# A change to a kernel

A Trainium2 kernel in raw Bass. Each change is traced through the code before it is run; then its result is given, and at the end why.

## The inputs

From the reference program:

~~~python
kernel_name = 'mk_gnn_preln_d2_gnn_r8_99d4df'
~~~

The reference program's inputs, by name, type and shape:

~~~text
x: float32 [6250, 256]
src: int32 [206250]
dst: int32 [206250]
edge_type_8: int32 [206250]
L0_gnn_weight: float32 [8, 256, 256]
L0_gnn_bias: float32 [256]
L1_gnn_W: float32 [256, 256]
L1_gnn_b: float32 [256]
~~~

## The kernel

This version passes the check below. Parts that the changes do not touch are left out, as marked.

~~~python
import concourse.bass as bass
from concourse import mybir
from contextlib import ExitStack
# ... lines 4 to 9 stand in the diff
SPAN = 4
PAIR = 2
PAD_DST = 30000.0
PAD_NEXT = 31000.0
FAR = 64.0
GROUP = 4
EARLY_GROUPS = 6
STAGED_GROUPS = 3
FIRST_BATCHES = 4
MOVE_SLOTS = 5
# ... lines 20 to 26 stand in the diff
LOTS_PER_BANK = 2
NHOT = 8
WRAP = 3
# ... lines 30 to 32 left out
LEAD = 3
# ... lines 34 to 39 left out
PROJECT_AT = (3, 7)
# ... lines 41 to 51 left out
        self.ncol = self.kt * P * LOT
# ... lines 53 to 55 left out
        self.sets = -(-self.nsub // P)
# ... lines 57 to 65 left out
def program(nc, x, src, dst, etype, w0, b0, w1, b1, out):
    f32, bf16, i32, i16 = mybir.dt.float32, mybir.dt.bfloat16, mybir.dt.int32, mybir.dt.int16
    ALU, ACT, AX = mybir.AluOpType, mybir.ActivationFunctionType, mybir.AxisListType
    D = Dims(x.shape[0], src.shape[0], x.shape[1], w0.shape[0])
# ... lines 70 to 76 stand in the diff
    ends_d = nc.dram_tensor("ends_d", (2, D.ncol + SPAN), f32).ap()
    records = nc.dram_tensor("records", (D.ncol * P + (SPAN + 1) * P, 2), i16).ap()
    offs_d = nc.dram_tensor("offs_d", (KT, P), i32).ap()
    whole = ExitStack()
    with whole:
        def sb(name, shape, dt, ctx=whole):
            return ctx.enter_context(nc.sbuf_tensor(name, shape, dt))
        def sem(name, ctx=whole):
            return ctx.enter_context(nc.semaphore(name))
        ident = sb("ident", [P, P], f32)
        identb = sb("identb", [P, P], bf16)
        ones = sb("ones", [P, P], bf16)
        iota = sb("iota", [P, R * WIN], bf16)
        iota4 = sb("iota4", [P, P, SPAN], bf16)
        LE = LOT * P
        eps = sb("eps", [P, 1], f32)
        bias0 = sb("bias0", [1, DF], f32)
        w0t = sb("w0t", [P, R, NB, DF], f32)
        startp = sb("startp", [P, D.sets, SUB + 1], f32)
# ... lines 96 to 98 left out
        offr = sb("offr", [1, D.segs, 12], i32)
        dinv = sb("dinv", [P, T], f32)
        ps_slot = whole.enter_context(nc.psum_tensor("ps_slot", [P, 6, 512], f32))
# ... lines 102 to 108 stand in the diff
            S = {k: sem("p_" + k) for k in names}
# ... lines 110 to 116 stand in the diff
            unsorted = sb("unsorted", [P, KT, LE], bf16, pro)
            xres = sb("xres", [P, T, DF], f32, pro)
            ef012 = sb("ef012", [P, 3, KT, LE], f32, pro)
            ef = [ef012[:, i, :, :] for i in range(3)] + [sb("ef3", [P, KT, LE], f32, pro)[:, :, :]]
            inw, top = ef[3], er[1]
            KC = KT * LOT
            ends = sb("ends", [P, 2, KC], f32, pro)
            near = sb("near", [P, 2, KC], f32, pro)
# ... lines 125 to 137 stand in the diff
            nb = sb("nb", [P, T], f32, pro)
            full = E // (P * LE)
            rest_rows = (E - full * P * LE) // LE
# ... lines 141 to 147 left out
            def _(eng):
                eng.wait_ge(S["memx"], 2)
                eng.dma_start(xres[HALF:P, 0, :], x[0:HALF, :]).then_inc(s_x[0], 16)
# ... lines 151 to 157 left out
                def compare_ends():
                    eng.wait_ge(S["ends"], 1)
                    eng.wait_ge(S["padf"], 1)
                    eng.dma_start(ends_d[:, D.ncol:D.ncol + SPAN], padf[:, :]).then_inc(S["endw"], 16)
                    for i in range(2):
                        eng.dma_start(ends_d[i, 0:D.ncol].rearrange("(k p q) -> p k q", p=P, q=LOT),
                                      ends[:, i, :].rearrange("p (k q) -> p k q", q=LOT)).then_inc(S["endw"], 16)
                    eng.wait_ge(S["endw"], 48)
                    for i, (r, o) in enumerate(((1, 0), (0, 1))):
                        eng.dma_start(near[:, i, :], ends_d[r, o:o + D.ncol].rearrange("(p c) -> p c", p=P)).then_inc(S["near"], 16)
                def window_starts():
                    eng.wait_ge(S["rel"], 1)
                    eng.dma_start(offs_d, relT[:, :]).then_inc(S["offw"], 16)
                    eng.wait_ge(S["offw"], 16)
                    row = offs_d.rearrange("(o k) p -> o (k p)", o=1)[:, 0:D.segs * LOTS].rearrange("o (s j) -> o s j", j=LOTS)
                    eng.dma_start(offr[:, :, 0:LOTS], row).then_inc(S["offrd"], 16)
# ... lines 174 to 184 stand in the diff
            @block.scalar
            def _(eng):
                eng.wait_ge(S["padm"], 4)
                for a, r in zip((dst, src, etype), er[0:3]):
                    eng.dma_start(r[:, 0:full, :], a[0:full * P * LE].rearrange("(k p j) -> p k j", p=P, j=LE)).then_inc(S["ld_e"], 16)
                    o = full * P * LE
                    eng.dma_start(r[0:rest_rows, full, :], a[o:o + rest_rows * LE].rearrange("(p j) -> p j", j=LE)).then_inc(S["ld_e"], 16)
                    if rest:
                        o += rest_rows * LE
                        eng.dma_start(r[rest_rows:rest_rows + 1, full, 0:rest], a[o:o + rest].rearrange("(p j) -> p j", p=1)).then_inc(S["ld_e"], 16)
                o = P + full * P * LE
                eng.dma_start(er[3][:, 0:full, :], dst[P:o].rearrange("(k p j) -> p k j", p=P, j=LE)).then_inc(S["many"], 16)
                eng.dma_start(er[3][0:next_rows, full, :], dst[o:o + next_rows * LE].rearrange("(p j) -> p j", j=LE)).then_inc(S["many"], 16)
                o += next_rows * LE
                eng.dma_start(er[3][next_rows:next_rows + 1, full, 0:next_rest], dst[o:o + next_rest].rearrange("(p j) -> p j", p=1)).then_inc(S["many"], 16)
                eng.wait_ge(S["const"], 8)
                def store_records():
# ... lines 202 to 204 left out
                    eng.dma_start(records[D.ncol * P:(D.ncol + SPAN + 1) * P, :].rearrange("(c e) q -> c (e q)", c=SPAN + 1), padr[:, :]).then_inc(S["recw"], 16)
                def root(li):
                    a, b = XL[li]
                    eng.wait_ge(S["agg"], li + 1)
                    eng.activation(rs[:, a:b], mv[:, a:b, 1], ACT.Sqrt, bias=eps[:, :]).then_inc(S["sd"], 1)
                def first(li):
                    eng.wait_ge(S["nbias"], li + 1)
                    a, b = XL[li]
                    for t in range(a, b):
                        last = eng.activation(xres[:, t, :], xres[:, t, :], ACT.Relu, scale=rs[:, t:t + 1], bias=nb[:, t:t + 1])
                    last.then_inc(S["h32"], 1)
                def cast_edges():
                    eng.wait_ge(S["ld_e"], 16 * 3 * n_edma)
                    eng.activation(ef[3][:, :, :], er[0][:, :, :], ACT.Copy).then_inc(S["cast"], 1)
                    eng.activation(ef[0][:, :, :], er[1][:, :, :], ACT.Copy, bias=float(HALF)).then_inc(S["cast"], 1)
# ... lines 220 to 225 stand in the diff
                    k = i % KT
                    m = min(P, D.cols // LOT - k * P)
                    eng.activation(dest[:, k * LE:k * LE + m * LOT].rearrange("p (l q) -> p q l", q=LOT),
                                   ps_slot[:, i % 6, 0:LE].rearrange("p (q l) -> p q l", q=LOT)[:, :, 0:m], ACT.Copy).then_inc(S["acp"], 1)
# ... lines 230 to 235 stand in the diff
                        cast_edges()
                    if li == 5:
                        sum_unsorted()
                    if li == 4:
                        store_records()
                    if li == 6:
                        for i in range(KT):
                            copy_keys(i)
# ... lines 244 to 249 stand in the diff
                eng.memset(xres[:, 0, :], 0.0).then_inc(S["memx"], 1)
                eng.memset(xres[:, T - 1, :], 0.0).then_inc(S["memx"], 1)
                eng.memset(er[0][:, full, :], int(PAD_DST)).then_inc(S["padm"], 1)
                eng.memset(er[1][:, full, :], 0).then_inc(S["padm"], 1)
                eng.memset(er[2][:, full, :], 0).then_inc(S["padm"], 1)
                eng.memset(er[3][:, full, :], int(PAD_NEXT)).then_inc(S["padm"], 1)
                eng.iota(chunk_id[:, :], [[P, KT]], base=0, channel_multiplier=1).then_inc(S["const"], 1)
                eng.memset(ident[:, :], 0.0).then_inc(S["cnst0"], 1)
                eng.memset(identb[:, :], 0.0).then_inc(S["cnst0"], 1)
                eng.wait_ge(S["cnst0"], 2)
                for m in (ident, identb):
                    eng.affine_select(out=m[:, :], in_=m[:, :], compare_op=ALU.not_equal, fill=1.0, base=0,
                                      pattern=[[-1, P]], channel_multiplier=1).then_inc(S["const"], 1)
                eng.iota(iota[:, :], [[1, R * WIN]], base=0, channel_multiplier=0,
                         allow_small_or_imprecise_dtypes=True).then_inc(S["const"], 1)
                eng.iota(iota4[:, :, :], [[1, P], [0, SPAN]], base=-HALF, channel_multiplier=0,
                         allow_small_or_imprecise_dtypes=True).then_inc(S["const"], 1)
                eng.memset(ones[:, :], 1.0).then_inc(S["const"], 1)
                eng.memset(onec[:, :], 1.0)
                eng.memset(padr[:, :], int(PAD_DST))
                eng.memset(eps[:, :], 1e-5).then_inc(S["const"], 1)
                eng.iota(startp[:, :, :], [[SUB * P, D.sets], [1, SUB + 1]], base=-HALF, channel_multiplier=SUB,
                         allow_small_or_imprecise_dtypes=True).then_inc(S["const"], 1)
                eng.memset(padf[:, :], PAD_DST).then_inc(S["padf"], 1)
                eng.wait_ge(S["ld_e"], 16 * 3 * n_edma)
                for i in range(2):
                    eng.tensor_copy(rec[:, :, :, i], er[i][:, :, :]).then_inc(S["rec"], 1)
# ... lines 277 to 282 stand in the diff
                ne = [0]
                def step(ins):
                    ne[0] += 1
                    ins.then_inc(S["epse"], 1)
                    if ahead(ne[0]):
                        eng.wait_ge(S["epse"], ne[0])
                def edge_ends():
                    eng.wait_ge(S["const"], 1)
# ... lines 291 to 300 left out
                def edge_offsets():
                    step(eng.tensor_reduce(base, ends[:, 0, :].rearrange("p (k q) -> p k q", q=LOT), AX.X, ALU.min))
                    step(eng.tensor_tensor(rel, base, orig, ALU.subtract))
                    step(eng.tensor_scalar(rel, rel, 0.0, float(LIM), ALU.max, ALU.min))
                    step(eng.tensor_tensor(base, rel, orig, ALU.add))
# ... lines 306 to 312 stand in the diff
                    eng.tensor_scalar(top[:, :, :], er[0][:, :, :], 1, None, ALU.bitwise_or).then_inc(S["top"], 1)
                def stats(li):
                    a, b = XL[li]
                    n_x = (a == 0) + (min(b, FULLT + 1) > max(a, 1)) + (b == T)
                    eng.wait_ge(s_x[li], 16 * n_x)
                    for t in range(a, b):
                        last = eng.bn_stats(st6[:, t, :], xres[:, t, :])
                    last.then_inc(S["stat"], 1)
                    eng.wait_ge(S["stat"], li + 1)
                    for t in range(a, b):
                        last = eng.bn_aggr(mv[:, t, :], st6[:, t, :])
                    last.then_inc(S["agg"], 1)
                def scales(li):
                    a, b = XL[li]
                    eng.wait_ge(S["sd"], li + 1)
# ... lines 328 to 333 stand in the diff
                    eng.wait_ge(S["ecp"], 1)
                    eng.memset(small[:, 5, 0:1], 0.0).then_inc(S["rel"], 1)
# ... lines 336 to 344 stand in the diff
                    elif n == 3:
                        step(eng.tensor_reduce(nbad[:, 1:2], bad[:, :], AX.X, ALU.add))
                    elif n == 4:
                        eng.wait_ge(S["many"], 48)
                        eng.wait_ge(S["top"], 1)
                        step(eng.scalar_tensor_tensor(top[:, :, :], top[:, :, :], 0.0, er[3][:, :, :], ALU.add, ALU.is_ge, accum_out=nbad[:, 3:4]))
                    elif n == 5:
                        eng.wait_ge(S["unsorted"], 2)
                        step(eng.tensor_reduce(nbad[:, 4:5], nbad[:, 1:4], AX.X, ALU.add))
                    elif n == 6:
                        eng.tensor_tensor(cnt_in[:, :], nbad[:, 0:1], nbad[:, 4:5], ALU.subtract).then_inc(S["inw"], 1)
# ... lines 356 to 365 left out
                scales(4)
                pair_ends()
# ... lines 368 to 376 stand in the diff
            @block.tensor
            def _(eng):
                eng.wait_ge(S["const"], 8)
                eng.wait_ge(S["cast"], 2)
                n = 0
                for a in (0, 1):
                    for k in range(KT):
                        if ahead(n - 5):
                            eng.wait_ge(S["acp"], n - 5)
                        if n == KT:
                            eng.wait_ge(S["edge"], 1)
                        for q in range(LOT):
                            last = eng.transpose(ps_slot[:, n % 6, q * P:(q + 1) * P], ef[a][:, k, q * P:(q + 1) * P], ident[:, :])
                        last.then_inc(S["etp"], 1)
# ... lines 391 to 401 left out
        with nc.If(inside == E):
            both_layers(nc, D, dict(table0=table0, table1=table1, x=x, x1_d=x1_d, out=out, idxT=idxT, key=keyT,
                                    records=records, ends_d=ends_d, startp=startp, offr=offr, iota=iota, iota4=iota4, ident=ident,
                                    identb=identb, ones=ones, w0=w0, w0t=w0t, w1=w1, b1=b1, bias0=bias0,
# ... lines 406 to 409 left out
def finishing(nc, D, layer, V, ctx, path):
    f32, bf16 = mybir.dt.float32, mybir.dt.bfloat16
    ALU, ACT = mybir.AluOpType, mybir.ActivationFunctionType
    first = layer == 0
    R = D.rel if first else 1
    NB, DF, DF3, T = D.nb, D.d, 3 * D.d, D.tiles
    xres, ps_proj, dinv = V.get("xres"), V["ps_proj"], V["dinv"]
    def sb(name, shape, dt):
        return ctx.enter_context(nc.sbuf_tensor(f"{name}_{path}{layer}", shape, dt))
    def sem(name):
        return ctx.enter_context(nc.semaphore(f"{path}{layer}_{name}"))
# ... lines 421 to 427 left out
    h32 = sb("h32", [P, DF], f32)
    r1 = sb("r1", [P, DF], f32) if first else None
# ... lines 430 to 439 left out
    def tile_io(eng, t, n=None):
# ... lines 441 to 476 left out
    def finish_dve(eng, t, n=None):
# ... lines 478 to 500 left out
            eng.tensor_tensor(r1[:, :], h32[:, :], hs[:, 0:DF], ALU.subtract).then_inc(E["r1"], 1)
            eng.wait_ge(E["r1"], t + 1)
            eng.wait_ge(E["mid"], t + 1)
            eng.tensor_tensor(hs[:, 2 * DF:DF3], r1[:, :], hs[:, DF:2 * DF], ALU.subtract).then_inc(E["lo"], 1)
# ... lines 505 to 508 left out
    def scale(eng, t, n):
# ... lines 510 to 521 left out
    def project(eng, t, part, act_share=True):
# ... lines 523 to 528 left out
        if first:
            if part == 0:
                eng.matmul(ps_proj[:, 0:DF], V["onef"][:, :], V["bias0"][:, :], start=True, stop=False)
            for r in range(part * R // 2, (part + 1) * R // 2):
                for b in range(NB):
                    last = eng.matmul(ps_proj[:, 0:DF], tile_in[:, b, r, :], V["w0t"][:, r, b, :], start=False,
                                      stop=(r == R - 1 and b == NB - 1))
        else:
            last = eng.matmul(ps_proj[:, 0:DF], tile_in[:, part, 0, :], V["w1s"][:, part, :],
# ... lines 538 to 542 left out
class Plan:
    def __init__(self, D):
# ... lines 545 to 548 left out
        self.win = {}
# ... lines 550 to 566 left out
        for n, b in self.turn_at.items():
            self.turn_win[b] = min(w for m, ws in self.win.items() if m + LEAD > n for w in ws)
        stored = [end * LOTS + 18 for _, end in D.batch]
# ... lines 570 to 572 left out
        started = set()
        self.moved = None
        pe, n, half = 0.0, 0, 0
# ... lines 576 to 582 stand in the diff
            while (half or todo) and pe + 1.2 <= limit and len(self.pieces.get(n, ())) < (2 if n < self.tail else 4):
                if n < self.counts_end and (n in self.pieces or n - 1 in self.pieces):
                    break
# ... lines 586 to 612 left out
        early = sum(len(self.pieces[n]) for n in self.pieces if n < self.counts_end)
        self.bank = [0 if i < early else (i - early) % 4 for i in range(len(order))]
        self.before = [max([j for j in range(i) if self.bank[j] == self.bank[i]], default=None) for i in range(len(order))]
# ... lines 616 to 640 left out
    def place_counts(self):
        self.count_buf, self.count_before, self.count_turn = [], [], []
        last = {}
# ... lines 644 to 653 left out
    def choose(self, D, n, todo, counted, stored):
# ... lines 655 to 664 left out
        return min(ready, key=lambda u: (u[1] != now, u[1], u[0]))
def both_layers(nc, D, V):
    f32, bf16, i16, i32 = mybir.dt.float32, mybir.dt.bfloat16, mybir.dt.int16, mybir.dt.int32
    ALU, ACT, AX = mybir.AluOpType, mybir.ActivationFunctionType, mybir.AxisListType
    f32r = mybir.dt.float32r
    R, NB, DF, DF3, T, SEGS = D.rel, D.nb, D.d, 3 * D.d, D.tiles, D.segs
# ... lines 671 to 676 stand in the diff
    HW = P // HALVES
    HSUB = HW // SUB
    GC = GROUP * P
    PL = Plan(D)
    idxT, iota, iota4, ident, identb, dinv, ps_slot, ps_proj, ps_aux = (
        V[k] for k in ("idxT", "iota", "iota4", "ident", "identb", "dinv", "ps_slot", "ps_proj", "ps_aux"))
    table1, x1_d = V["table1"], V["x1_d"]
    sums_d = nc.dram_tensor("sums_d", (P, NB, EARLY_GROUPS * GC), f32).ap()
    degrees_d = nc.dram_tensor("degrees_d", (D.sets * P, SUB), f32).ap()
    counts_d = nc.dram_tensor("counts_d", (T * HALVES, P, T * HW), bf16).ap()
# ... lines 687 to 689 left out
    with ExitStack() as ctx:
        def sb(name, shape, dt):
            return ctx.enter_context(nc.sbuf_tensor(f"{name}_f", shape, dt))
# ... lines 693 to 702 stand in the diff
        mv = sb("mv", [P, 2], f32)
# ... lines 704 to 717 stand in the diff
        less = keys[:, SPAN * P:3 * SPAN * P]
        kl_w = less.rearrange("p (s e) -> p s e", s=2 * SPAN)
# ... lines 720 to 723 left out
        hots = sb("hots", [P, NHOT * SPAN * (MW + P)], bf16)
        hot_m = hots[:, 0:NHOT * SPAN * MW].rearrange("p (a s m) -> p a s m", s=SPAN, m=MW)
# ... lines 726 to 732 left out
        sums_e = sb("sums_e", [P, NB, EARLY_GROUPS * GC], f32)
        early = sums_e[:, :, :].rearrange("p b c -> p (b c)")
        ends_all = early[:, 0:D.ncol]
        ends_less = early[:, D.ncol:D.ncol + D.ncol // 2].bitcast(bf16)
        w_half = R // 2 * NB * DF
# ... lines 738 to 743 stand in the diff
        sums_h = hots[:, 0:2 * NB * HC].bitcast(f32).rearrange("p (b c) -> p b c", b=NB)
        xin, zz, yy, hh = (acc_flat[:, a * DF:b * DF].rearrange("p (a d) -> p a d", d=DF)
# ... lines 746 to 752 left out
        numbers = ps_slot[:, IOTA_BANK, :].bitcast(bf16)
        lo_numbers = numbers[:, 0:SPAN * P].rearrange("p (l s) -> p l s", s=SPAN)
# ... lines 755 to 760 stand in the diff
        s_nt = sem("numbers_turned")
        s_nr = sem("number_rows")
# ... lines 763 to 771 left out
        s_rows = [sem(f"rows{k}") for k in range(RING0)]
        s_gap = sem("gap")
        s_oh = sem("onehot")
# ... lines 775 to 829 left out
        def lot_part(n):
            a = (n % LOTS) % LOTS_PER_BANK * NQ * WIN
            return ps_slot[:, fill_of(n) % LOT_BANKS, a:a + NQ * WIN]
# ... lines 833 to 837 left out
        def counts_stored(g):
            end = D.group[g][1]
            parts = 16 * sum(parts_of(t) for t in range(end))
# ... lines 841 to 870 left out
        def place(t):
            g, i = divmod(t, GROUP)
            home, a, _ = group_columns(g, True)
            return home, a + i * P
        def chain_slots(t):
            base = (t + 1) * LOTS + 9 if t < T - 2 else PL.nlot + 1 + 2 * (t - (T - 2))
            return base, base + 1, base + 2
        STAGE_A = {chain_slots(t)[0]: t for t in range(T)}
        STAGE_B = {chain_slots(t)[1]: t for t in range(T)}
        STAGE_C = {chain_slots(t)[2]: t for t in range(T)}
        turn_of = {w: b for b, w in PL.turn_win.items()}
# ... lines 882 to 888 stand in the diff
                    eng.wait_ge(s_kw, 2 * b)
                eng.wait_ge(s_first, b + 2)
                eng.indirect_dma_start(recs[:, :], None, V["records"],
                                       bass.IndirectOffsetOnAxis(ap=firstx[:, b:b + 1], axis=0)).then_inc(s_look[b % 2], 16)
            def fetch(b):
                eng.wait_ge(s_off, b + 1)
                for i in range(SPAN):
                    eng.indirect_dma_start(recs[:, i * 2 * P:(i + 1) * 2 * P], None, V["records"],
                                           bass.IndirectOffsetOnAxis(ap=record[:, i:i + 1], axis=0)).then_inc(s_rec, 16)
# ... lines 898 to 915 left out
        def _(eng):
# ... lines 917 to 1041 left out
        def _(eng):
# ... lines 1043 to 1084 left out
            def stage_b(t):
# ... lines 1086 to 1088 left out
                eng.activation(hs[:, t % 2, DF:DF2], x_home(t), ACT.Relu, scale=ab[:, 0:1], bias=ab[:, 1:2]).then_inc(E["h32"], 1)
                eng.wait_ge(E["h32"], t + 1)
                eng.activation(hs[:, t % 2, 0:DF].bitcast(f32r), hs[:, t % 2, DF:DF2], ACT.Copy).then_inc(E["hi"], 1)
            def widen(i):
# ... lines 1093 to 1099 left out
                eng.wait_ge(s_ab[PL.count_buf[u]], 16 * PL.count_turn[u])
                counts = counts_of(u)[:, :, t * HW:(t + 1) * HW]
                eng.activation(wide_of(i, u).rearrange("p (h c) -> p h c", c=HW), counts, ACT.Copy).then_inc(s_wide, 1)
# ... lines 1103 to 1116 stand in the diff
            def copy_numbers():
                eng.wait_ge(s_nt, 1)
                eng.activation(number_rows[:, 0:SPAN * P], turned_numbers[:, 0:SPAN * P], ACT.Copy).then_inc(s_nr, 1)
                eng.activation(number_rows[0:MW, SPAN * P:(SPAN + 1) * P], turned_numbers[0:MW, SPAN * P:(SPAN + 1) * P], ACT.Copy).then_inc(s_nr, 1)
# ... lines 1121 to 1160 left out
        def _(eng):
# ... lines 1162 to 1166 left out
            def accumulate(n, off):
                s, j = divmod(n, LOTS)
# ... lines 1169 to 1172 left out
                    eng.wait_ge(s_zero, 2)
                if n == LOTS:
                    eng.wait_ge(s_zero, WRAP + 1)
# ... lines 1176 to 1183 stand in the diff
                eng.wait_ge(s_xt[t % 2], 16 * (t // 2 + 1))
                eng.tensor_tensor(x_home(t), ps_proj[:, 0:DF], x_home(t), ALU.add).then_inc(E["x1"], 1)
                eng.wait_ge(E["x1"], t + 1)
# ... lines 1187 to 1189 left out
                eng.tensor_scalar(v2[:, 1:2], dinv[:, t:t + 1], 1.0, None, ALU.add)
                eng.bn_aggr(mv[:, :], st6[:, :]).then_inc(E["agg"], 1)
                eng.wait_ge(E["agg"], t + 1)
                eng.tensor_scalar(v2[:, 0:1], mv[:, 1:2], 1e-5, None, ALU.add).then_inc(E["v2"], 1)
# ... lines 1194 to 1203 left out
                eng.tensor_tensor(hs[:, t % 2, DF:DF2].bitcast(f32r), hs[:, t % 2, DF:DF2], hs[:, t % 2, 0:DF], ALU.subtract).then_inc(E["lo"], 1)
# ... lines 1205 to 1236 left out
            def window_keys(b, step):
                if step == 0:
# ... lines 1239 to 1242 left out
                    for i in range(SPAN):
                        last = eng.tensor_scalar(key_w[:, i, :], rec2[:, i, :, 0], V["startp"][:, b, PAIR * i:PAIR * i + 1], FAR, ALU.subtract, ALU.mult)
# ... lines 1245 to 1267 left out
            def add_dense(u, half):
                i = piece_no(u, half)
                first = PL.units[u][2]
# ... lines 1271 to 1314 left out
            off = None
            lots_added = 0
            for n in range(PL.slots):
                ended = n - 1
                if 0 <= ended < PL.nlot and ended + 1 == lots_until(fill_of(ended)):
                    for lot in range(lots_added, ended + 1):
                        s, j = divmod(lot, LOTS)
                        if j == 0:
                            off = starts(s)
# ... lines 1324 to 1350 left out
        def _(eng):
            def sum_lot(n):
                o = lot_part(n)
                k = n % RING0
                eng.wait_ge(s_rows[k], 16 * LOT * (n // RING0 + 1))
                eng.wait_ge(s_oh, n + 1)
                f = fill_of(n)
# ... lines 1358 to 1366 stand in the diff
                if part == 0:
                    if t == 0:
                        eng.wait_ge(s_wc, R)
                    eng.wait_ge(s_acc, min(t + 1, SEGS) * LOTS)
# ... lines 1371 to 1374 left out
                for r in range(part * R // 2, (part + 1) * R // 2):
                    for b in range(NB):
                        last = eng.matmul(ps_proj[:, 0:DF], acc[:, b * R + r, a:a + P], V["w0t"][:, r, b, :], start=False,
                                          stop=(r == R - 1 and b == NB - 1))
                if part == 1:
                    last.then_inc(s_proj, 1)
            def count(w):
# ... lines 1382 to 1387 left out
                for j in range(SPAN):
                    last = eng.matmul(o[:, j * MW:(j + 1) * MW], hot_lo[:, w % NHOT, :, j], hot_m[:, w % NHOT, j, :], start=True, stop=True)
                last.then_inc(s_cnt, 1)
            def turn_keys(b):
# ... lines 1392 to 1394 left out
                for k, of in enumerate((key_w, lo_w)):
                    for i in range(SPAN):
                        last = eng.transpose(turned(b)[:, (k * SPAN + i) * P:(k * SPAN + i + 1) * P], of[:, i, :], identb[:, :])
                last.then_inc(s_tp, 1)
            def dense(u, half):
                g, b, first, k = PL.units[u]
# ... lines 1401 to 1409 left out
                for t in range(m):
# ... lines 1411 to 1413 left out
                    for p in range(2):
                        last = eng.matmul(o, stash[:, k % 2, t, p * DF + half * P:p * DF + (half + 1) * P].bitcast(f32r), wide_of(w, u),
# ... lines 1416 to 1419 left out
            def project1(k):
# ... lines 1421 to 1430 left out
                for b in range(NB):
                    last = eng.matmul(o, home[:, b, a:a + P], w1s[:, b, :], start=(b == 0), stop=(b == NB - 1))
                last.then_inc(s_pj, 1)
            def turn_weights(r):
# ... lines 1435 to 1438 left out
                for ib in range(NB):
                    for ob in range(NB):
                        last = eng.transpose(weight_bank[r % 2][:, ib * DF + ob * P:ib * DF + (ob + 1) * P],
                                             w_raw[r * 2 // R][:, r % (R // 2), ob, ib * P:(ib + 1) * P], ident[:, :])
                last.then_inc(s_wt, 1)
            def turn_numbers():
# ... lines 1445 to 1451 stand in the diff
                eng.transpose(m_numbers, number_rows[0:MW, SPAN * P:(SPAN + 1) * P], identb[0:MW, 0:MW]).then_inc(s_np, 1)
            turn_numbers()
            for n in range(PL.slots):
                if n < PL.nlot:
                    sum_lot(n)
                if 1 <= n < R + 1:
                    turn_weights(n - 1)
                if n < PL.nlot and n >= LOTS and n % LOTS in PROJECT_AT:
# ... lines 1460 to 1472 left out
def aggregate_any(nc, D, layer, V):
    f32, bf16, i32 = mybir.dt.float32, mybir.dt.bfloat16, mybir.dt.int32
    ALU, AX = mybir.AluOpType, mybir.AxisListType
    first = layer == 0
    R = D.rel if first else 1
    NB, DF, DF3, T, E_, CH = D.nb, D.d, 3 * D.d, D.tiles, D.e, D.chunks
# ... lines 1479 to 1485 left out
    with ExitStack() as ctx:
        def sb(name, shape, dt):
            return ctx.enter_context(nc.sbuf_tensor(f"{name}_a{layer}", shape, dt))
        def sem(name):
            return ctx.enter_context(nc.semaphore(f"a{layer}_{name}"))
        xres = sb("xres", [P, T, DF], f32) if first else None
# ... lines 1492 to 1494 left out
        w_raw = sb("w_raw", [P, R, NB, DF], f32) if first else None
        F = finishing(nc, D, layer, dict(V, xres=xres, onef=onef, w1s=w1s, bias1=bias1), ctx, "g")
# ... lines 1497 to 1499 left out
        drow, trow = sb("drow", [P, P], i32), sb("trow", [P, P], i32)
        dcol, tcol = sb("dcol", [P, 1], i32), sb("tcol", [P, 1], i32)
# ... lines 1502 to 1508 stand in the diff
        s_c = sem("const")
        s_ch = sem("chain")
        s_zero, s_copy = sem("zero"), sem("copy")
        s_ld, s_idx, s_kidx, s_row, s_old = sem("ld"), sem("idx"), sem("kidx"), sem("row"), sem("old")
        s_vals, s_mm, s_new, s_put = sem("vals"), sem("mm"), sem("new"), sem("put")
# ... lines 1514 to 1520 stand in the diff
                body(c)
        def tiles(body, eng):
# ... lines 1523 to 1526 left out
        with nc.Block() as block:
            @block.gpsimd
            def _(eng):
                if first:
                    eng.memset(xres[:, 0, :], 0.0).then_inc(s_xz, 1)
                    eng.memset(xres[:, T - 1, :], 0.0).then_inc(s_xz, 1)
# ... lines 1533 to 1556 left out
            def _(eng):
# ... lines 1558 to 1578 left out
                def body(c):
# ... lines 1580 to 1584 left out
                    for a, row, col in ((dst_p, drow, dcol), (typ_p, trow, tcol)):
                        part = a[bass.ds(c * P, P)]
# ... lines 1587 to 1591 left out
            def _(eng):
                n = [0]
                def step(ins, at=0):
                    n[0] += 1
                    ins.then_inc(s_ch, 1)
                    if ahead(at + n[0]):
                        eng.wait_ge(s_ch, at + n[0])
# ... lines 1599 to 1607 left out
                def body(c):
                    n[0] = 0
                    at = SETUP + c * STEPS
                    if ahead(16 * c):
                        eng.wait_ge(s_row, 16 * c)
                    eng.tensor_scalar(idx[:, :], idxT[:, bass.ds(c, 1)], 1.0, None, ALU.mult).then_inc(s_idx, 1)
# ... lines 1614 to 1621 left out
                    eng.tensor_scalar(kidx[:, :], kcol[:, :], float(HALF * R), None, ALU.add).then_inc(s_kidx, 1)
                    step(eng.tensor_scalar(same[:, :], krow[:, :], kcol[:, :], None, ALU.is_equal), at)
                    step(eng.tensor_tensor(dup[:, :], same[:, :], tri[:, :], ALU.mult), at)
                    step(eng.tensor_reduce(ndup[:, :], dup[:, :], AX.X, ALU.add), at)
                    step(eng.tensor_scalar(ndup[:, :], ndup[:, :], 1.0, 4e6, ALU.min, ALU.mult), at)
# ... lines 1627 to 1637 stand in the diff
                    eng.wait_ge(s_mm, c + 1)
                    eng.tensor_tensor(old[:, :], ps_aux[:, 0:SW], old[:, :], ALU.add).then_inc(s_new, 1)
                chunks(body, eng)
            @block.scalar
            def _(eng):
                if first:
                    for r in range(R):
                        eng.wait_ge(s_wt, r + 1)
                        eng.activation(V["w0t"][:, r, :, :].rearrange("p b o -> p (b o)"), ps_slot[:, r % 4, 0:NB * DF],
                                       mybir.ActivationFunctionType.Copy).then_inc(s_wc, 1)
            @block.tensor
            def _(eng):
                if first:
                    eng.wait_ge(s_wraw, 16)
                    for r in range(R):
                        if r >= 4:
                            eng.wait_ge(s_wc, r - 3)
                        for ib in range(NB):
                            for ob in range(NB):
                                last = eng.transpose(ps_slot[:, r % 4, ib * DF + ob * P:ib * DF + (ob + 1) * P],
# ... lines 1658 to 1663 left out
        with nc.Block() as block:
            @block.sync
            def _(eng):
# ... lines 1667 to 1679 left out
            def _(eng):
                def body(t):
                    if ahead(CH + 1 + t):
                        eng.wait_ge(s_new, CH + 1 + t)
                    for i in range(R * NB):
                        r, b = divmod(i, NB)
                        last = eng.transpose(ps_slot[:, i // 4, (i % 4) * P:(i % 4 + 1) * P], big[:, r, b * P:(b + 1) * P], ident[:, :])
# ... lines 1687 to 1691 left out
            def _(eng):
                tiles(lambda t: F["finish_act"](eng, t), eng)
            @block.vector
            def _(eng):
                eng.sem_inc(s_free, 1)
                def body(t):
# ... lines 1698 to 1711 left out
                    for q in range(-(-R // per)):
                        m = min(per, R - q * per)
                        last = eng.tensor_copy(tin[:, q * per:q * per + m, :, :],
# ... lines 1715 to 1736 left out
~~~

## The check

Each version is built for the chip and then run in the instruction-level simulator with its race detector on. The run must end, and the outputs must be finite and agree with the reference within bounds. A version can fail by a data race, a semaphore race, a deadlock, NaN or inf, wrong values, a read of memory that it has not written, or a refusal by the build. The simulator fills memory that was never written with NaN and refuses most reads of bytes that still belong to an earlier tile.

## Change 1, to the kernel above

~~~diff
--- before.py
+++ after.py
@@ -4,6 +4,8 @@
 P = 128
 LOT = 3
 WIN = 16
+REACH = ((0, 8), (0, 16), (6, 16))
+ORDER = (1, 0, 2)
 HALF = 64
 LOTS = 11
 SUB = 8
@@ -20,7 +22,8 @@
 BATCH = 5
 BATCHES = (5, 5, 5, 5, 5, 5, 5, 5, 3, 2, 2, 3)
 HALVES = 2
-RING0 = 7
+RING0 = 6
+NP = 3
 HOTS = 5
 AHEAD = 4
 LOT_BANKS = 2
@@ -70,7 +73,7 @@
     N, E, DF, R, NB, KT, T = D.n, D.e, D.d, D.rel, D.nb, D.kt, D.tiles
     DF3 = 3 * DF
     LIM = 2 * P - WIN
-    table0 = nc.dram_tensor("table0", (T * P, DF), f32).ap()
+    table0 = nc.dram_tensor("table0", (T * P, DF3), bf16).ap()
     table1 = nc.dram_tensor("table1", (T * P, 2 * DF), f32).ap()
     table1_any = nc.dram_tensor("table1_any", (T * P, DF3), bf16).ap()
     x1_d = nc.dram_tensor("x1_d", (T * P, DF), f32).ap()
@@ -102,7 +105,7 @@
         ps_proj = whole.enter_context(nc.psum_tensor("ps_proj", [P, 512], f32))
         ps_aux = whole.enter_context(nc.psum_tensor("ps_aux", [P, 512], f32))
         with ExitStack() as pro:
-            names = ("ld_e", "ld_c", "const", "memx", "edge", "etp", "ecp", "epse", "offw",
+            names = ("hi", "r1", "r1_late", "mid", "lo", "ld_e", "ld_c", "const", "memx", "edge", "etp", "ecp", "epse", "offw",
                      "offrd", "stat", "agg", "sd", "rstd", "nbias", "h32",
                      "padm", "rel", "cnst0", "inw", "cntp", "cnt", "ends", "endw",
                      "near", "padf", "acp", "rec", "recw", "many", "top", "unsorted", "cast")
@@ -110,7 +113,8 @@
             BT = 5
             XL = [(a, min(a + BT, T)) for a in range(0, T, BT)]
             NX = len(XL)
-            s_t0 = sem("p_t0")
+            FIRST_LATE, NPB, MID_LAG = NX - 2, 6, 4
+            s_t0 = [sem(f"p_t0_{i}") for i in range(NX)]
             s_x = [sem(f"p_x_{i}") for i in range(len(XL))]
             er = [sb(f"er{i}", [P, KT, LE], i32, pro) for i in range(4)]
             rec = sb("rec", [P, KT, LE, 2], i16, pro)
@@ -125,13 +129,14 @@
             bad = sb("bad", [P, KC], f32, pro)
             padf = sb("padf", [2, SPAN], f32, pro)
             padr = sb("padr", [SPAN + 1, 2 * P], i16, pro)
-            nbad = sb("nbad", [P, 5], f32, pro)
+            nbad = sb("nbad", [P, 5 + LOT], f32, pro)
             cnt_in = sb("cnt_in", [P, 1], f32, pro)
             onec = sb("onec", [P, 1], f32, pro)
             chunk_id = sb("chunk_id", [P, KT], i32, pro)
             seg_i = sb("seg_i", [P, KT], i32, pro)
             small = sb("small", [P, 6, KT], f32, pro)
             relT = sb("relT", [KT, P], i32, pro)
+            parts = sb("parts", [P, NPB, BT, DF3], bf16, pro)
             st6 = sb("st6", [P, T, 6], f32, pro)
             mv = sb("mv", [P, T, 2], f32, pro)
             rs = sb("rs", [P, T], f32, pro)
@@ -174,11 +179,12 @@
                 for li, (a, b) in enumerate(XL):
                     if li == 3:
                         compare_ends()
-                    eng.wait_ge(S["h32"], li + 1)
-                    eng.dma_start(table0[a * P:b * P, :].rearrange("(t p) d -> p t d", p=P), xres[:, a:b, :]).then_inc(s_t0, 16)
+                    eng.wait_ge(S["lo"], li + 1)
+                    eng.dma_start(table0[a * P:b * P, :].rearrange("(t p) d -> p t d", p=P), parts[:, li % NPB, 0:b - a, :]).then_inc(s_t0[li], 16)
                     if li == NX - 2:
                         window_starts()
-                eng.wait_ge(s_t0, 16 * NX)
+                for li in range(NX):
+                    eng.wait_ge(s_t0[li], 16)
                 eng.wait_ge(S["ld_c"], 16)
                 eng.wait_ge(S["offrd"], 16)
                 eng.wait_ge(S["near"], 32)
@@ -220,6 +226,19 @@
                 def sum_unsorted():
                     eng.wait_ge(S["unsorted"], 1)
                     eng.activation(unsorted[:, :, :], unsorted[:, :, :], ACT.Relu, accum_out=nbad[:, 2:3]).then_inc(S["unsorted"], 1)
+                def part_hi(li):
+                    a, b = XL[li]
+                    eng.wait_ge(S["h32"], li + 1)
+                    if li >= NPB:
+                        eng.wait_ge(s_t0[li - NPB], 16)
+                    eng.activation(parts[:, li % NPB, 0:b - a, 0:DF], xres[:, a:b, :], ACT.Copy).then_inc(S["hi"], 1)
+                def part_mid(li):
+                    a, b = XL[li]
+                    if li < FIRST_LATE:
+                        eng.wait_ge(S["r1"], li + 1)
+                    else:
+                        eng.wait_ge(S["r1_late"], li - FIRST_LATE + 1)
+                    eng.activation(parts[:, li % NPB, 0:b - a, DF:2 * DF], xres[:, a:b, :], ACT.Copy).then_inc(S["mid"], 1)
                 def copy_keys(i):
                     eng.wait_ge(S["etp"], i + 1)
                     dest = (idxT[:, :], keyT[:, :])[i // KT]
@@ -230,6 +249,7 @@
                 root(0)
                 for li in range(NX):
                     first(li)
+                    part_hi(li)
                     if li + 1 < NX:
                         root(li + 1)
                     if li == 1:
@@ -244,6 +264,10 @@
                     if li == 7:
                         for i in range(KT, 2 * KT):
                             copy_keys(i)
+                    if li >= MID_LAG:
+                        part_mid(li - MID_LAG)
+                for li in range(NX - MID_LAG, NX):
+                    part_mid(li)
                 eng.wait_ge(S["recw"], 32)
             @block.gpsimd
             def _(eng):
@@ -277,6 +301,10 @@
                 eng.memset(unsorted[:, :, LE - 1:LE], 0.0)
                 eng.wait_ge(S["cast"], 1)
                 eng.tensor_tensor(unsorted[:, :, 0:LE - 1], ef[3][:, :, 0:LE - 1], ef[3][:, :, 1:LE], ALU.subtract).then_inc(S["unsorted"], 1)
+                for li in range(FIRST_LATE):
+                    a, b = XL[li]
+                    eng.wait_ge(S["hi"], li + 1)
+                    eng.tensor_tensor(xres[:, a:b, :], xres[:, a:b, :], parts[:, li % NPB, 0:b - a, 0:DF], ALU.subtract).then_inc(S["r1"], 1)
             @block.vector
             def _(eng):
                 seg_f, base, rel, orig = (small[:, i, :] for i in range(4))
@@ -306,7 +334,7 @@
                 def edge_keys():
                     bc = small[:, 1, :].unsqueeze(2).to_broadcast([P, KT, LE])
                     step(eng.tensor_tensor(ef[2][:, :, :], ef[3][:, :, :], bc, ALU.subtract))
-                    eng.scalar_tensor_tensor(ef[1][:, :, :], er[2][:, :, :], float(WIN), ef[2][:, :, :], ALU.mult, ALU.add).then_inc(S["edge"], 1)
+                    eng.scalar_tensor_tensor(ef[1][:, :, :], ef[2][:, :, :], float(R), er[2][:, :, :], ALU.mult, ALU.add).then_inc(S["edge"], 1)
                 def pair_ends():
                     eng.wait_ge(S["rec"], 2)
                     eng.wait_ge(S["cast"], 2)
@@ -328,6 +356,14 @@
                     eng.reciprocal(rs[:, a:b], rs[:, a:b]).then_inc(S["rstd"], 1)
                     eng.wait_ge(S["rstd"], li + 1)
                     eng.scalar_tensor_tensor(nb[:, a:b], mv[:, a:b, 0], -1.0, rs[:, a:b], ALU.mult, ALU.mult).then_inc(S["nbias"], 1)
+                def rest_late(li):
+                    a, b = XL[li]
+                    eng.wait_ge(S["hi"], li + 1)
+                    eng.tensor_tensor(xres[:, a:b, :], xres[:, a:b, :], parts[:, li % NPB, 0:b - a, 0:DF], ALU.subtract).then_inc(S["r1_late"], 1)
+                def part_lo(li):
+                    a, b = XL[li]
+                    eng.wait_ge(S["mid"], li + 1)
+                    eng.tensor_tensor(parts[:, li % NPB, 0:b - a, 2 * DF:DF3], xres[:, a:b, :], parts[:, li % NPB, 0:b - a, DF:2 * DF], ALU.subtract).then_inc(S["lo"], 1)
                 def copy_starts():
                     eng.wait_ge(S["etp"], 2 * KT + 1)
                     eng.tensor_copy(relT[:, :], ps_slot[0:KT, 2 * KT % 6, 0:P]).then_inc(S["ecp"], 1)
@@ -336,9 +372,15 @@
                 def check_part(n):
                     if n == 0:
                         eng.wait_ge(S["etp"], 2 * KT)
-                        step(eng.tensor_scalar(inw[:, :, :], ef[2][:, :, :], 0.0, None, ALU.is_ge))
+                        for c, (lo, _) in enumerate(REACH):
+                            last = eng.tensor_scalar(inw[:, :, c * P:(c + 1) * P], ef[2][:, :, c * P:(c + 1) * P], float(lo), None, ALU.is_ge)
+                        step(last)
                     elif n == 1:
-                        step(eng.scalar_tensor_tensor(inw[:, :, :], ef[2][:, :, :], float(WIN), inw[:, :, :], ALU.is_lt, ALU.mult, accum_out=nbad[:, 0:1]))
+                        for c, (_, hi) in enumerate(REACH):
+                            last = eng.scalar_tensor_tensor(inw[:, :, c * P:(c + 1) * P], ef[2][:, :, c * P:(c + 1) * P], float(hi),
+                                                            inw[:, :, c * P:(c + 1) * P], ALU.is_lt, ALU.mult, accum_out=nbad[:, 5 + c:6 + c])
+                        step(last)
+                        step(eng.tensor_reduce(nbad[:, 0:1], nbad[:, 5:5 + LOT], AX.X, ALU.add))
                     elif n == 2:
                         eng.wait_ge(S["near"], 32)
                         step(eng.tensor_tensor(bad[:, :], near[:, 1, :], near[:, 0, :], ALU.is_lt))
@@ -368,9 +410,23 @@
                 for li in range(6, NX):
                     stats(li)
                     scales(li - 1)
+                    part_lo(li - 6)
                 scales(NX - 1)
+                part_lo(4)
+                check_part(0)
+                part_lo(5)
+                check_part(1)
+                check_part(2)
+                rest_late(FIRST_LATE)
+                check_part(3)
+                part_lo(6)
+                rest_late(FIRST_LATE + 1)
+                part_lo(7)
                 copy_starts()
-                for n in range(7):
+                part_lo(8)
+                check_part(4)
+                part_lo(9)
+                for n in (5, 6):
                     check_part(n)
                 eng.wait_ge(S["cntp"], 1)
                 eng.tensor_scalar(n_inside[:, :], ps_aux[0:1, 0:1], 0.0, None, ALU.max).then_inc(S["cnt"], 1)
@@ -576,7 +632,7 @@
         while todo or half or n < self.tail:
             pe = max(pe, n * PACE)
             if n < self.nlot:
-                pe += 1.3 + 0.28 * len(self.win.get(n - LEAD, ())) + (3.45 if n >= LOTS and n % LOTS in PROJECT_AT else 0.0)
+                pe += 0.8 + 0.28 * len(self.win.get(n - LEAD, ())) + (3.45 if n >= LOTS and n % LOTS in PROJECT_AT else 0.0)
             elif n == self.nlot:
                 pe += 14.0
             limit = (n + 1) * PACE + (3.0 if n < self.nlot else 0.0)
@@ -671,6 +727,7 @@
     DF2 = 2 * DF
     NQ = NB * R
     W = R * WIN
+    ONE = [sum(hi - lo for lo, hi in REACH[:c]) * R for c in range(LOT + 1)]
     LIM = 2 * P - WIN
     MW = T * PAIR
     NW = D.nw
@@ -693,10 +750,10 @@
         def sem(name):
             return ctx.enter_context(nc.semaphore(f"f_{name}"))
         acc = sb("acc", [P, NQ, (WRAP + 1) * P], f32)
-        rows = sb("rows", [P, RING0 * LOT * DF], f32)
-        rows0 = rows[:, :].rearrange("p (k c d) -> p k c d", c=LOT, d=DF)
-        onehot = sb("onehot", [P, HOTS, LOT, W], f32)
-        gap = sb("gap", [P, 2, LOT, W], bf16)
+        rows = sb("rows", [P, RING0 * LOT * DF3], bf16)
+        rows0 = rows[:, :].rearrange("p (k c d) -> p k c d", c=LOT, d=DF3)
+        onehot = sb("onehot", [P, HOTS, ONE[LOT]], bf16)
+        gap = sb("gap", [P, 2, ONE[LOT]], bf16)
         xt = sb("xt", [P, 2, DF], f32)
         hs = sb("hs", [P, 2, DF2], f32)
         st6 = sb("st6", [P, 6], f32)
@@ -704,14 +761,12 @@
         v2 = sb("v2", [P, 2], f32)
         r2 = sb("r2", [P, 2], f32)
         ab = sb("ab", [P, 2], f32)
-        iota_m = sb("iota_m", [P, MW], bf16)
         LOOK = (SPAN + 1) * P
         recs = sb("recs", [P, LOOK * 2], i16)
         rec2 = recs[:, 0:SPAN * P * 2].rearrange("p (s e q) -> p s e q", s=SPAN, q=2)
         record = sb("record", [P, SPAN], i32)
         n_less = sb("n_less", [P, SUB + 1], f32)
         firstx = sb("firstx", [P, D.sets], i32)
-        n_ends = sb("n_ends", [P, D.sets], f32)
         degrees = sb("degrees", [P, 2, SUB], f32)
         keys = sb("keys", [P, 9 * SPAN * P], bf16)
         hi_i = keys[:, 0:SPAN * P].bitcast(i16).rearrange("p (s e) -> p s e", s=SPAN)
@@ -738,6 +793,7 @@
         w_raw = [home.rearrange("p (r b d) -> p r b d", r=R // 2, b=NB)
                  for home in (staging[:, :, :, :].rearrange("p a t w -> p (a t w)").bitcast(f32)[:, 0:w_half],
                               early[:, D.ncol + D.ncol // 2:D.ncol + D.ncol // 2 + w_half])]
+        n_ends = early[:, D.ncol + D.ncol // 2 + w_half:D.ncol + D.ncol // 2 + w_half + D.sets]
         acc_flat = acc[:, :, :].rearrange("p q w -> p (q w)")
         HC = (EARLY_GROUPS - STAGED_GROUPS) * GC + T * P - 2 * EARLY_GROUPS * GC
         sums_l = staging[:, :, :, :].rearrange("p a t w -> p (a t w)").bitcast(f32)[:, 0:NB * STAGED_GROUPS * GC].rearrange("p (b c) -> p b c", b=NB)
@@ -755,6 +811,7 @@
         m_numbers = numbers[:, SPAN * P:SPAN * P + MW]
         turned_numbers = ps_slot[:, COUNT_BANK, :].bitcast(bf16)
         number_rows = hots[:, 0:(SPAN + 1) * P]
+        iota_m = hots[:, (SPAN + 1) * P:(SPAN + 1) * P + MW]
         bias_w = hs[0:1, 0, 0:3 * DF // 2].bitcast(bf16).rearrange("o (p d) -> o p d", d=DF)
         bias_r = [hs[0:1, 1, 0:DF], hs[0:1, 1, DF:2 * DF]]
         s_iota = sem("iota")
@@ -882,7 +939,7 @@
         block = ctx.enter_context(nc.Block())
         @block.gpsimd
         def _(eng):
-            eng.iota(iota_m[:, :], [[int(FAR), PAIR], [1, T]], base=0, channel_multiplier=0,
+            eng.iota(iota_m, [[int(FAR), PAIR], [1, T]], base=0, channel_multiplier=0,
                      allow_small_or_imprecise_dtypes=True).then_inc(s_iota, 1)
             def look(b):
                 if b > 0:
@@ -1103,14 +1160,14 @@
             def build_gap(n):
                 if n >= 2:
                     eng.wait_ge(s_oh, n - 1)
-                for c in range(LOT):
-                    last = eng.activation(gap[:, n % 2, c, :], iota[:, :], ACT.Abs, scale=-1.0, bias=V["key"][:, n * LOT + c:n * LOT + c + 1])
+                for c, (lo, hi) in enumerate(REACH):
+                    last = eng.activation(gap[:, n % 2, ONE[c]:ONE[c + 1]], iota[:, lo * R:hi * R], ACT.Abs, scale=-1.0, bias=V["key"][:, n * LOT + c:n * LOT + c + 1])
                 last.then_inc(s_gap, 1)
             def build_onehot(n):
                 eng.wait_ge(s_gap, n + 1)
                 if n >= HOTS:
                     eng.wait_ge(s_pe, n - HOTS + 1)
-                eng.activation(onehot[:, n % HOTS, :, :], gap[:, n % 2, :, :], ACT.Relu, scale=-1.0, bias=1.0).then_inc(s_oh, 1)
+                eng.activation(onehot[:, n % HOTS, :], gap[:, n % 2, :], ACT.Relu, scale=-1.0, bias=1.0).then_inc(s_oh, 1)
             def copy_weights(r):
                 eng.wait_ge(s_wt, r + 1)
                 eng.activation(V["w0t"][:, r, :, :].rearrange("p b o -> p (b o)"), weight_bank[r % 2][:, :], ACT.Copy).then_inc(s_wc, 1)
@@ -1176,8 +1233,8 @@
                 if j == 0 and s > 0:
                     eng.wait_ge(s_ring, ring_before(s))
                 a = block_of(s)
-                win = acc[:, :, a:a + 2 * P][:, :, bass.ds(off[j], WIN)]
-                part = lot_part(n).rearrange("p (q w) -> p q w", w=WIN)
+                win = acc[:, :, a:a + 2 * P][:, :, bass.ds(off[j], WIN)].rearrange("p (b r) w -> p b r w", b=NB)
+                part = lot_part(n).rearrange("p (b w r) -> p b r w", b=NB, w=WIN)
                 eng.tensor_tensor(win, part, win, ALU.add).then_inc(s_acc, 1)
             def stage_a(t):
                 eng.wait_ge(s_proj, t + 1)
@@ -1358,9 +1415,12 @@
                 if f >= LOT_BANKS:
                     eng.wait_ge(s_acc, lots_until(f - LOT_BANKS))
                 for b in range(NB):
-                    for c in range(LOT):
-                        last = eng.matmul(o[:, b * W:(b + 1) * W], rows0[:, k, c, b * P:(b + 1) * P], onehot[:, n % HOTS, c, :],
-                                          start=(c == 0), stop=(c == LOT - 1))
+                    for i, c in enumerate(ORDER):
+                        lo, hi = REACH[c]
+                        for part in range(NP):
+                            last = eng.matmul(o[:, b * W + lo * R:b * W + hi * R], rows0[:, k, c, part * DF + b * P:part * DF + (b + 1) * P],
+                                              onehot[:, n % HOTS, ONE[c]:ONE[c + 1]],
+                                              start=(i == 0 and part == 0), stop=(i == LOT - 1 and part == NP - 1))
                 last.then_inc(s_pe, 1)
             def project(t, part):
                 a = block_of(t)
@@ -1445,7 +1505,7 @@
                 for i in range(SPAN):
                     eng.transpose(turned_numbers[:, i * P:(i + 1) * P], iota4[:, i * (P // SPAN):(i + 1) * (P // SPAN), :].rearrange("p l s -> p (l s)"), identb[:, :])
                 eng.wait_ge(s_iota, 1)
-                eng.transpose(turned_numbers[0:MW, SPAN * P:(SPAN + 1) * P], iota_m[:, :], identb[:, :]).then_inc(s_nt, 1)
+                eng.transpose(turned_numbers[0:MW, SPAN * P:(SPAN + 1) * P], iota_m, identb[:, :]).then_inc(s_nt, 1)
                 eng.wait_ge(s_nr, 2)
                 for i in range(SPAN):
                     eng.transpose(numbers[:, i * P:(i + 1) * P], number_rows[:, i * P:(i + 1) * P], identb[:, :])
@@ -1502,7 +1562,7 @@
         krow, same, dup = sb("krow", [P, P], f32), sb("same", [P, P], f32), sb("dup", [P, P], f32)
         kcol, ndup, wcol = sb("kcol", [P, 1], f32), sb("ndup", [P, 1], f32), sb("wcol", [P, 1], f32)
         idx, kidx, widx = sb("idx", [P, 1], i32), sb("kidx", [P, 1], i32), sb("widx", [P, 1], i32)
-        grow = sb("grow", [P, DF], f32) if first else sb("grow", [P, DF3], bf16)
+        grow = sb("grow", [P, DF3], bf16)
         vals, old = sb("vals", [P, SW], f32), sb("old", [P, SW], f32)
         big = sb("big", [P, R, SW], f32)
         selff = sb("selff", [P, DF], f32)
@@ -1514,7 +1574,7 @@
         s_big, s_self, s_tp, s_free = sem("big"), sem("self"), sem("tp"), sem("free")
         s_xz, s_x, s_w1 = sem("x_zero"), sem("x"), sem("second_weights")
         s_wraw, s_wt, s_wc = sem("weights_in"), sem("weights_turned"), sem("weights_copied")
-        SETUP, STEPS = 4, 11 if first else 10
+        SETUP, STEPS = 4, 12 if first else 10
         def chunks(body, eng):
             body(0)
             with eng.Fori(1, CH) as c:
@@ -1627,11 +1687,8 @@
                     step(eng.scalar_tensor_tensor(wcol[:, :], kcol[:, :], float(HALF * R), ndup[:, :], ALU.add, ALU.add), at)
                     step(eng.tensor_copy(widx[:, :], wcol[:, :]), at)
                     eng.wait_ge(s_row, 16 * (c + 1))
-                    if first:
-                        step(eng.tensor_copy(vals[:, 0:DF], grow[:, :]), at)
-                    else:
-                        step(eng.tensor_tensor(vals[:, 0:DF], grow[:, 0:DF], grow[:, DF:2 * DF], ALU.add), at)
-                        step(eng.tensor_tensor(vals[:, 0:DF], vals[:, 0:DF], grow[:, 2 * DF:DF3], ALU.add), at)
+                    step(eng.tensor_tensor(vals[:, 0:DF], grow[:, 0:DF], grow[:, DF:2 * DF], ALU.add), at)
+                    step(eng.tensor_tensor(vals[:, 0:DF], vals[:, 0:DF], grow[:, 2 * DF:DF3], ALU.add), at)
                     assert n[0] == STEPS
                     eng.sem_inc(s_vals, 1)
                     eng.wait_ge(s_old, 16 * (c + 1))
~~~

### Trace

1. Hunks in order.
- Constants: `REACH`, `ORDER`, `NP = 3`; `RING0` 7→6.
- `table0`: (T*P, DF3) bf16.
- Semaphores: `hi`, `r1`, `r1_late`, `mid`, `lo`; `s_t0` becomes NX semaphores.
- SBUF: `nbad` 5→8 columns; new `parts` [P,6,5,DF3] bf16.
- Sync stores `parts` instead of `xres`.
- Scalar: `part_hi`, `part_mid`. GpSimd: residual loop. Vector: `rest_late`, `part_lo`, a key with stride R, checks split by chunk and interleaved.
- Plan: `pe` increment 1.3→0.8.
- Main phase: `rows` and `onehot` become bf16, `gap` changes its shape; `iota_m` moves into `hots`, `n_ends` into `early`.
- `accumulate` regroups the PSUM columns; `sum_lot` issues nine matmuls per b.
- General path: `grow` bf16 for both layers, `STEPS` 12.

2. Sizes. R=8, NB=2, DF=256 fit the name and `NQ`. `part_lo(li - 6)` runs to 3 and the explicit calls run 4 to 9, so NX=10 and FIRST_LATE=8. GpSimd makes residuals 0..7, Vector 8 and 9. Each `li` gets exactly one hi, mid and lo.

3. Does the prologue deadlock? `part_hi(6)` waits `s_t0[0]`, which needs lo 1, hence mid 1. `part_mid(0)` is issued in Scalar's trip 4 after `part_hi(4)` and needs r1 1. GpSimd reaches r1 after `cast` 1, raised in Scalar trip 1. Vector issues `part_lo(0)` in trip 6 after `scales(5)`, whose `sd` 6 comes from `root(5)` in Scalar trip 4. Trip 6 of Scalar first needs `nbias` 7, from `scales(6)` in Vector trip 7, after `part_lo(0)`. The chain runs forward.

4. Later trips. `part_hi(9)` needs `s_t0[3]`: `part_lo(3)` in Vector trip 9 needs mid 4, which is Scalar trip 7. Sync does `compare_ends` before store 3, and its `ends` and `padf` producers do not depend on store 3. The tail `part_lo(4)` needs mid 5 (Scalar trip 8) and `part_lo(5)` mid 6 (trip 9). `rest_late(8)` needs hi 9, `rest_late(9)` hi 10. Mid 9 and 10 need `r1_late` 1 and 2, issued before `part_lo(8)` and `part_lo(9)`. `check_part(2)` needs `near` 32, from sync after store 2, and lo 3 is already issued by then. `window_starts` sits after store 8 and needs `rel`, which `copy_starts` raises before `part_lo(8)`. No cycle in the printed lines.

5. Are `parts` slots overwritten too early? Slot 0 is reused at li=6. Scalar waits `s_t0[0]` ≥16 before hi 6; mid 6 follows on the same engine; lo 6 waits mid 7. GpSimd's read of the old hi finished before mid 0, so before the store. One semaphore per store avoids the mixed DMA increments the Trainium skill's DMA page warns of. The `xres` residual is written after hi and read after r1 or `r1_late`; the Vector read is ordered through `mid`. At the block's end sync waits every `s_t0`, so release of `parts` is covered.

6. Is `inw`, which is `ef[3]`, overwritten while GpSimd still reads it for `unsorted`? Scalar's `sum_unsorted` in trip 5 waits `unsorted` 1; `root(9)` follows in trip 8; Vector's `scales(9)` waits that `sd` before `check_part(0)`. Ordered. The three accumulators fill columns 5, 6, 7, and `step(last)` waits before the reduction reads `nbad[:, 5:8]`. Vector is strict FIFO by the Trainium skill's TensorE page, so the last completion covers the first two; column 0 is written by the reduction alone.

7. Does chunk c mean the same in check and use? `copy_keys` puts q of lot l at `l*LOT+q`, from `ef[..., q*P:(q+1)*P]`. `build_gap` takes `n*LOT+c`. Same chunk. An edge outside its REACH lowers the count and selects the other path.

8. Key and one-hot. Key = 8*rel + type, at most 127; `iota` runs 0..127, exact in bf16. REACH gives ONE = [0, 64, 192, 272]. Gap widths 64, 128, 80 equal the iota slices. Pads give huge gaps, and Relu gives 0. Gap and one-hot are fully written before use: one `s_oh` covers the whole slot.

9. PSUM. For each b, order (1,0,2): chunk 1, part 0 starts over all 128 columns, later matmuls add on 0..63 and 48..127. The PSUM page of the Trainium skill says a start clears bits over the whole bank; b=0 is complete when b=1 starts, and the other lot is complete too. Columns 0..47 receive their last product from chunk 0, without a stop, which comes on chunk 2's last matmul; that page states that `last_mm` changes nothing on hardware. All 128 columns are written.

10. Columns are (b, w, r); `accumulate` views them as b r w, and `acc` index is b*R+r, as `project` reads. `part` has free steps 128, 1, 8: three free dims, no partition step among them. Each element is read once. PSUM is one of the two inputs, which is legal.

11. Values. hi = bf16(h), mid = bf16(h−hi), lo = the rest: 24 bits, times an exact 1, summed in fp32. The general path sums the three parts in fp32; one step is replaced by two, so 11→12 agrees with the assert.

12. Aliases. `iota_m` occupies `hots` columns 640..739 for MW≈100, past `number_rows`, within 32*(MW+128). It is written under `s_iota` and read by the transpose before the second set of transposes, which also read `hots` and raise `s_np`. `n_ends` starts at ncol+ncol/2+2048 = 4928 for KT=5, inside 6144, past `w_raw[1]`. Its hidden users and the later writers of `early` are left out.

13. Space. Main phase: rows 21504→27648, onehot 7680→2720, gap 1536→1088, less `iota_m` and `n_ends`: about +500 B. Prologue: `parts` adds 46080 B. With T≈48, KT=5: xres 49152, er 30720, rec 7680, unsorted 3840, ef 30720, parts 46080, small ones about 3000, whole-life buffers about 38000: near 209000 of about 212,800 B. Several lines are left out, so the sum is only approximate; it leaves a small margin. Semaphores grow by 14 net; the total cannot be formed.

14. The Plan change makes more dense pieces fit a slot. Its guards remain, but the resulting order cannot be replayed here.

15. Weighing: no printed line yields a fault. The riskiest new access is reuse of `parts` slot 0 at li=6, closed by `eng.wait_ge(s_t0[li - NPB], 16)`. Residual risk is a build refusal for space, then a deadlock from the changed plan. The forecast is that the version passes.

Verdict before the run: it passes the check (chance of passing: 75 in 100).

### Result

The version passed the check. It also gave the right result on a Trainium2 chip.

## Why change 1 passed

A near version failed with a semaphore race:

~~~text
SemaphoreRace: Activation (I-200) waits for semaphore $138 p_t0 >= 16, which can be met by SP (I-67) (incremented it to 16) and also by SP (I-69) (incremented it to 32): on hardware the wait may pass after either.
~~~

From that version to this one:

~~~diff
--- before.py
+++ after.py
@@ -115,5 +115,5 @@
             NX = len(XL)
             FIRST_LATE, NPB, MID_LAG = NX - 2, 6, 4
-            s_t0 = sem("p_t0")
+            s_t0 = [sem(f"p_t0_{i}") for i in range(NX)]
             s_x = [sem(f"p_x_{i}") for i in range(len(XL))]
             er = [sb(f"er{i}", [P, KT, LE], i32, pro) for i in range(4)]
@@ -181,8 +181,9 @@
                         compare_ends()
                     eng.wait_ge(S["lo"], li + 1)
-                    eng.dma_start(table0[a * P:b * P, :].rearrange("(t p) d -> p t d", p=P), parts[:, li % NPB, 0:b - a, :]).then_inc(s_t0, 16)
+                    eng.dma_start(table0[a * P:b * P, :].rearrange("(t p) d -> p t d", p=P), parts[:, li % NPB, 0:b - a, :]).then_inc(s_t0[li], 16)
                     if li == NX - 2:
                         window_starts()
-                eng.wait_ge(s_t0, 16 * NX)
+                for li in range(NX):
+                    eng.wait_ge(s_t0[li], 16)
                 eng.wait_ge(S["ld_c"], 16)
                 eng.wait_ge(S["offrd"], 16)
@@ -230,5 +231,5 @@
                     eng.wait_ge(S["h32"], li + 1)
                     if li >= NPB:
-                        eng.wait_ge(s_t0, 16 * (li - NPB + 1))
+                        eng.wait_ge(s_t0[li - NPB], 16)
                     eng.activation(parts[:, li % NPB, 0:b - a, 0:DF], xres[:, a:b, :], ACT.Copy).then_inc(S["hi"], 1)
                 def part_mid(li):
~~~

The tightest place is the reuse of the six `parts` slots. At li=6 Scalar's `part_hi` rewrites slot 0 while stores of later groups may be in flight, so it must know that store 0 itself has finished reading. This version has one semaphore per store, and `eng.wait_ge(s_t0[li - NPB], 16)` can be met only by that store's 16.

In the near version all stores incremented one `s_t0`, and the wait was `eng.wait_ge(s_t0, 16 * (li - NPB + 1))`, 16 at li=6. The message names two SP instructions, incrementing to 16 and to 32: likely stores 0 and 1. Nothing orders store 1's increments after the wait, or after store 0's increments. The DMA page of the Trainium skill gives the rule: engines finish independently, so with two DMAs in flight on one semaphore, a later DMA's early increments can fill the count before the earlier one has landed. The final wait on all ten semaphores keeps the old drain before `parts` is released.

The rest of the handover is chained: hi, residual (`r1` or `r1_late`), mid, lo, store, each waiting on its predecessor's count. The simulator and the chip both accepted it.

The trace in hindsight. Step 5 decided it: it named the slot reuse and the per-store wait, and step 15 chose the same line.

Step 3's "raised in Scalar trip 1" holds: `if li == 1:`, printed in the diff as line 235 of the old file, stands directly above `cast_edges()`. Step 13 guessed T≈48 and KT=5, and step 12 used KT=5 for 4928; neither value is printed. Steps 4, 12 and 14 also leaned on left-out lines.

The pass settles the doubts about space, the readers of `n_ends`, and the changed plan.

To carry over. When a staging buffer fed to overlapping DMA stores becomes a ring, check that each reuse wait names a semaphore that only the slot's own store can raise to that value, or whose other increments are ordered after the wait or after the increments it counts.
